# A change to a kernel

A Trainium2 kernel in Tile. Each change is traced through the code before it is run; then its result is given, and at the end why.

## The inputs

From the reference program:

~~~python
kernel_name = 'mk_cond_seq_d1_seqx_r2_8b4419'
_drawn_inputs = setup_inputs
def setup_inputs(seed: int=0):
    np.random.seed(seed)
    _w = jnp.asarray
    def _rec_inputs():
        import jax
        import jax.numpy as jnp
        _rk = jax.random.key(seed)
        x = -0.0003929 + 0.9999 * jax.random.normal(jax.random.fold_in(_rk, 1), (4, 1024, 512), jnp.float32)
        _lenS = 1024 - jax.random.randint(jax.random.fold_in(_rk, 7), (4,), 0, max(1, 1024 // 4) + 1, jnp.int32)
        _lenS2 = 1024 - jax.random.randint(jax.random.fold_in(_rk, 8), (4,), 0, max(1, 1024 // 4) + 1, jnp.int32)
        cond_256 = -0.0209273 + 1.04763 * jax.random.normal(jax.random.fold_in(_rk, 11), (4, 128), jnp.float32)
        return (x, cond_256)
    x, cond_256 = _rec_inputs()
    def _L0_cond_setup():
        import jax, jax.numpy as jnp
        import numpy as np
        EPS = 1e-06
        def act_quant(x):
            scale = 127.0 / jnp.clip(jnp.max(jnp.abs(x), axis=-1, keepdims=True), 1e-05, None)
            return jnp.clip(jnp.round(x * scale), -128.0, 127.0) / scale
        def weight_quant(w):
            scale = 1.0 / jnp.clip(jnp.mean(jnp.abs(w)), 1e-05, None)
            return jnp.clip(jnp.round(w * scale), -1.0, 1.0) / scale
        key = jax.random.key(seed)
        k0, k1, k2, k3, k4 = jax.random.split(key, 5)
        B, S, D, FF, C = (4, 2048, 512, 2048, 128)
        return {'x': jax.random.normal(k0, (B, S, D), jnp.float32), 'cond': jax.random.normal(k1, (B, C), jnp.float32), 'norm_w': jax.random.normal(k2, (D, C), jnp.float32) * 0.02, 'up_w': jax.random.normal(k3, (2 * FF, D), jnp.float32) * 0.02, 'down_w': jax.random.normal(k4, (D, FF), jnp.float32) * 0.02}
    _L0_cond_all = _L0_cond_setup()
    _L0_cond_in = {k: v for k, v in _L0_cond_all.items() if k in ('norm_w', 'up_w', 'down_w')}
    del _L0_cond_all
    return {'x': x, 'cond_256': cond_256, 'L0_cond_norm_w': _L0_cond_in['norm_w'], 'L0_cond_up_w': _L0_cond_in['up_w'], 'L0_cond_down_w': _L0_cond_in['down_w']}
def setup_inputs(seed=0):
    import zlib
    import numpy as np
    out = dict(_drawn_inputs(seed))
    spreads = {}
    factors = {}
    for name, (base, spread) in spreads.items():
        noise = np.random.default_rng([zlib.crc32(name.encode()), seed]).standard_normal(out[name].shape)
        drawn = base * np.exp(spread * noise) if base else spread * noise
        out[name] = jnp.asarray(drawn.astype(out[name].dtype))
    for name, factor in factors.items():
        out[name] = (out[name] * factor).astype(out[name].dtype)
    return out
~~~

## The kernel

This version passes the check below. Parts that the changes do not touch are left out, as marked.

~~~python
from contextlib import ExitStack
import concourse.bass as bass
import concourse.tile as tile
from concourse import bass_isa, mybir
from concourse.masks import make_identity
from concourse._compat import with_exitstack
F32 = mybir.dt.float32
F16 = mybir.dt.float16
BF16 = mybir.dt.bfloat16
I32 = mybir.dt.int32
AF = mybir.ActivationFunctionType
ALU = mybir.AluOpType
AX = mybir.AxisListType
PSUM = bass.MemoryType.PSUM
P = 128
EXPONENT = 0x7F800000
MAGIC = 1.5 * 2.0**23
EPS = 1e-6
W_UP = 2.0**12
X_UP = 2.0**8
C_ALL = 7
SX = {0: 0, 1: 1, 4: 2, 5: 3, 6: 4}
SY = {3: 0, 2: 1}
@with_exitstack
def glu_quant_kernel(
    ctx: ExitStack,
    tc: tile.TileContext,
    x: bass.AP,
    cond: bass.AP,
    norm_w: bass.AP,
    up_w: bass.AP,
    down_w: bass.AP,
    out: bass.AP,
):
    nc = tc.nc
    PE, ACT, DVE, POOL, SP = nc.tensor, nc.scalar, nc.vector, nc.gpsimd, nc.sync
    B, S, D = x.shape
    C = cond.shape[1]
    FF = down_w.shape[1]
    TOK = 512
    HALF = D // 2
    NA = TOK // P
    NK = D // P
    NJ = FF // P
    xf = x.flatten_outer_dims()
    of = out.flatten_outer_dims()
    xv = xf.rearrange("(b h a r) d -> b a r h d", b=B, h=2, a=NA)
    G = P // B
    cpool = ctx.enter_context(tc.tile_pool(name="const", bufs=1))
    sm = ctx.enter_context(tc.tile_pool(name="small", bufs=2))
    wpool = ctx.enter_context(tc.tile_pool(name="work", bufs=2))
    psum = ctx.enter_context(tc.tile_pool(name="psum", bufs=2, space=PSUM))
    ident = cpool.tile([P, P], F32, name="ident")
    make_identity(nc, ident)
    neghalf = cpool.tile([P, 4], F32, name="neghalf")
    DVE.memset(neghalf, -0.5)
    one = cpool.tile([P, 1], F32, name="one")
    DVE.memset(one, 1.0)
    ones = one.to_broadcast([P, P])
    R = cpool.tile([P, 2, NA * 2048], F32, name="R")
    M_AT = NA * C_ALL * HALF
    NSLOT = NJ + 2
    H = cpool.tile([P, NSLOT, 2, TOK], F32, name="H")
    wd = cpool.tile([P, NJ, D], BF16, name="wd")
    SXY = cpool.tile([P, 2, 7, 2, HALF], F16, name="SXY")
    s_dram = tc.dram_tile([NJ, P, 7 * 2 * HALF], F16, name="s_dram")
    rows_dram = tc.dram_tile([P, D], F32, name="rows_dram")
    def t_view(b):
        v = R[:, b % 2].bitcast(F16)[:, : NA * C_ALL * 2 * HALF]
        return v.rearrange("p (a c l k t) -> p a c l k t", a=NA, c=C_ALL, l=2, k=2)
    def q_view(b):
        v = R[:, b % 2].bitcast(BF16)
        return v.rearrange("p (h j t) -> p h j t", h=2, j=NJ)
    def m_view(b, h):
        return R[:, b % 2, M_AT + TOK * h : M_AT + TOK * (h + 1)]
    XP = R[:, 0, 0:4096].bitcast(F16)
    XP = XP.rearrange("p (l k t) -> p l k t", l=2, k=NK)
    S_more = R[:, 0, 4096 : 4096 + 7 * HALF].bitcast(F16).rearrange(
        "p (c w f) -> p c w f", c=7, w=2
    )
    A21 = R[:, 0, 6144 : 6144 + 768].bitcast(F16).rearrange("p (n w f) -> p n w f", n=3, w=2)
    def s_tile(g):
        if g >= NJ:
            return SXY[:, (g + 1) % 2]
        return S_more if g % 3 == 2 else SXY[:, g % 3]
    def h_slots(g, n=1):
        s = g % NSLOT
        return H[:, s : s + n]
    def pow2_floor(t):
        ti = t.bitcast(I32)
        DVE.tensor_scalar(ti, ti, EXPONENT, None, ALU.bitwise_and)
    def bank(tag, bufs, shape=None, name=None):
        return psum.tile(shape or [P, TOK], F32, name=name or tag, tag=tag, bufs=bufs)
    def po_bank(name, shape=None):
        return bank("po", 3, shape, name)
    condT = cpool.tile([P, B], F32, name="condT")
    scT = cpool.tile([P, NK, B], F32, name="scT")
    dx = cpool.tile([P, B], F32, name="dx")
    ux = cpool.tile([P, B], F32, name="ux")
    nw = R[:, 1, 0:512].rearrange("p (k c) -> p k c", k=NK)
    nwT = R[:, 1, 512:1024]
    cg = R[:, 1, 1024:1152].rearrange("p (b o) -> p b o", b=B)
    junk = R[:, 1, 2048:4096].rearrange("p (n d) -> p n d", d=D)
    cn = sm.tile([B, C], F32, name="cn", bufs=1)
    def cond_load():
        SP.dma_start(out=nw, in_=norm_w.rearrange("(k p) c -> p k c", p=P))
        ACT.dma_start(out=cn, in_=cond)
    def cond_prep():
        pc = bank("E", 2, [P, B], "pc")
        PE.transpose(pc, cn, ident[:B, :B])
        DVE.tensor_copy(condT, pc)
        pt = bank("E", 2, [P, D], "pt")
        for k in range(NK):
            PE.transpose(pt[:, k * P : (k + 1) * P], nw[:, k, :], ident)
        DVE.tensor_copy(nwT, pt)
        pq = bank("A", 2, [P, NK, B], "pq")
        for k in range(NK):
            PE.matmul(pq[:, k, :], nwT[:, k * P : (k + 1) * P], condT, start=True, stop=True)
        DVE.tensor_scalar(scT, pq, 1.0, None, ALU.add)
    def cond_range():
        mx = sm.tile([P, B], F32, name="mx", bufs=1)
        DVE.tensor_reduce(
            mx, scT.rearrange("p k b -> p b k"), AX.X, ALU.max, apply_absolute_value=True
        )
        pm = bank("A", 2, [B, P], "pm")
        PE.transpose(pm, mx, ident)
        d4 = sm.tile([B, 1], F32, name="d4", bufs=1)
        DVE.tensor_reduce(d4, pm, AX.X, ALU.max)
        DVE.tensor_scalar(d4, d4, 1e-30, None, ALU.max)
        pow2_floor(d4)
        dg = sm.tile([B, B], F32, name="dg", bufs=1)
        DVE.tensor_scalar(dg, ident[:B, :B], d4, 1.0 / X_UP, ALU.mult, ALU.mult)
        pd = bank("A", 2, [P, B], "pd")
        PE.matmul(pd, ones[:B, :], dg, start=True, stop=True)
        DVE.tensor_copy(dx, pd)
        DVE.reciprocal(ux, dx)
        DVE.tensor_scalar(scT[:, :, 0], scT[:, :, 0], ux[:, 0:1], None, ALU.mult)
    def cond_rows():
        DVE.tensor_copy(cg, condT.rearrange("p (b o) -> p b o", o=1).to_broadcast([P, B, G]))
        pq = po_bank("pq_rows")
        PE.matmul(pq, cg.rearrange("p b o -> p (b o)"), nwT, start=True, stop=True)
        rows = junk[:, 0]
        DVE.tensor_scalar(rows, pq, 1.0, None, ALU.add)
        SP.dma_start(out=rows_dram, in_=rows)
    def cond_load_scale(b):
        sc = wpool.tile([P, D], F32, name=f"sc_{b}", tag="sc", bufs=1)
        for n in range(P // G):
            SP.dma_start(out=sc[n * G : (n + 1) * G, :], in_=rows_dram[b * G : (b + 1) * G, :])
        return sc
    def cond_bring(b, sc):
        DVE.tensor_scalar(sc, sc, ux[:, b : b + 1], None, ALU.mult)
    sw = cpool.tile([P, NJ, 2], F32, name="sw")
    sg0 = sm.tile([P, NJ, 2], F32, name="sg_0", tag="sg")
    up_v = up_w.rearrange("(t j p) d -> j p t d", t=2, p=P)
    W_SLOT = {1: 12, 2: 13, 0: 14}
    iv = {}
    pw = {}
    def wn(j):
        return H[:, W_SLOT[j % 3]]
    def wf(j):
        return H[:, 15 + j % 2].rearrange("p t (n f) -> p (t n) f", n=2)
    sf = H[:, 17].rearrange("p t (n f) -> p (t n) f", n=2)
    def w_load(j):
        for t in (1, 0):
            SP.dma_start(out=wn(j)[:, t], in_=up_v[j][:, t])
    def w_range(j):
        am = sm.tile([P, 2], F32, name=f"wam_{j}", tag="wam")
        DVE.tensor_reduce(am, wn(j), AX.X, ALU.max, apply_absolute_value=True)
        DVE.tensor_scalar(am, am, 1e-30, None, ALU.max)
        pow2_floor(am)
        DVE.tensor_scalar(sw[:, j, :], am, 1.0 / W_UP, None, ALU.mult)
        iv[j] = sm.tile([P, 2], F32, name=f"iv_{j}", tag="iv", bufs=3)
        DVE.reciprocal(iv[j], sw[:, j, :])
        DVE.tensor_scalar(sg0[:, j, :], sw[:, j, :], dx[:, 0:1], None, ALU.mult)
    def w_scale(j):
        for t in (1, 0):
            w = wn(j)[:, t]
            POOL.tensor_scalar(w, w, iv[j][:, t : t + 1], 1.0, ALU.mult, ALU.mult)
    def w_turn(j, banks=None):
        pw[j] = banks or [po_bank(f"pw_{j}_{t}") for t in (1, 0)]
        for n, t in enumerate((1, 0)):
            for k in range(NK):
                PE.transpose(
                    pw[j][n][:, k * P : (k + 1) * P], wn(j)[:, t, k * P : (k + 1) * P], ident
                )
    def a_parts(j):
        s = s_tile(j)
        return s[:, 0:2], A21[:, j % 3], s[:, 5]
    def w_high(j):
        gate, a21, a22 = a_parts(j)
        g, v = (p.rearrange("p (n f) -> p n f", n=2) for p in pw[j])
        ACT.copy(gate[:, :, 0], g)
        ACT.copy(a21[:, 0], v[:, 0])
        ACT.copy(a22[:, 0], v[:, 1])
    def w_low(j):
        gate, a21, a22 = a_parts(j)
        g, v = (p.rearrange("p (n f) -> p n f", n=2) for p in pw[j])
        DVE.tensor_tensor(gate[:, :, 1], g, gate[:, :, 0], ALU.subtract)
        DVE.tensor_tensor(a21[:, 1], v[:, 0], a21[:, 0], ALU.subtract)
        DVE.tensor_tensor(a22[:, 1], v[:, 1], a22[:, 0], ALU.subtract)
    def w_evac(j):
        for n in range(2):
            ACT.copy(wf(j)[:, 2 * n : 2 * n + 2].rearrange("p n f -> p (n f)"), pw[j][n])
    def s_sums(j):
        a11, a12, a21, a22 = (wf(j)[:, n] for n in range(4))
        POOL.tensor_tensor(sf[:, 0], a21, a22, ALU.add)
        POOL.tensor_tensor(sf[:, 2], a11, a21, ALU.subtract)
        POOL.tensor_tensor(sf[:, 1], sf[:, 0], a11, ALU.subtract)
        POOL.tensor_tensor(sf[:, 3], a12, sf[:, 1], ALU.subtract)
    def s_parts(j):
        s = s_tile(j)
        return (s[:, 2:5], sf[:, 0:3]), (s[:, 6:7], sf[:, 3:4])
    def s_high(j):
        for s, f in s_parts(j):
            ACT.copy(s[:, :, 0], f)
    def s_low(j, eng):
        for s, f in s_parts(j):
            eng.tensor_tensor(s[:, :, 1], f, s[:, :, 0], ALU.subtract)
    def s_spill(j):
        SP.dma_start(out=s_dram[j], in_=s_tile(j).rearrange("p c w f -> p (c w f)"))
    CUT = 5 * 2 * HALF
    def s_load_x(g):
        s = s_tile(g)[:, 0:5].rearrange("p c w f -> p (c w f)")
        SP.dma_start(out=s, in_=s_dram[g % NJ, :, :CUT])
    def s_load_y(g):
        s = s_tile(g)[:, 5:7].rearrange("p c w f -> p (c w f)")
        SP.dma_start(out=s, in_=s_dram[g % NJ, :, CUT:])
    wmean = cpool.tile([P, 1], F32, name="wmean")
    wsc = cpool.tile([P, 1], F32, name="wsc")
    wsum = cpool.tile([P, 2 * NK], F32, name="wsum")
    HF = FF // 2
    ND = 2 * NK
    def d_part(n):
        return R[:, 1, n * HF : (n + 1) * HF]
    def d_load(n):
        c, u = n // 2, n % 2
        SP.dma_start(out=d_part(n), in_=down_w[c * P : (c + 1) * P, u * HF : (u + 1) * HF])
    def d_sum(n):
        jk = wpool.tile([P, HF], BF16, name=f"djk_{n}", tag="gm", bufs=1)
        ACT.activation(jk, d_part(n), AF.Abs, accum_out=wsum[:, n : n + 1])
    def d_total():
        part = sm.tile([P, 1], F32, name="wpart", bufs=1)
        DVE.tensor_reduce(part, wsum, AX.X, ALU.add)
        pm = po_bank("pmean", [P, 1])
        PE.matmul(pm, ones, part, start=True, stop=True)
        DVE.tensor_scalar(wmean, pm, 1.0 / (D * FF), 1e-5, ALU.mult, ALU.max)
        DVE.reciprocal(wsc, wmean)
    def d_round(n):
        dn = d_part(n)
        DVE.tensor_scalar(dn, dn, wsc, 1.0, ALU.mult, ALU.min)
        DVE.tensor_scalar(dn, dn, -1.0, MAGIC, ALU.max, ALU.add)
    def d_put(n):
        c, u = n // 2, n % 2
        tn = wpool.tile([P, HF], BF16, name=f"tn_{n}", tag="gm", bufs=1)
        ACT.activation(tn, d_part(n), AF.Copy, bias=-MAGIC)
        SP.dma_start_transpose(wd[:, u * NJ // 2 : (u + 1) * NJ // 2, c * P : (c + 1) * P], tn)
    def rsqrt(ssq, rs):
        DVE.tensor_scalar(ssq, ssq, 1.0 / D, EPS, ALU.mult, ALU.add)
        POOL.tensor_tensor(rs, ssq, neghalf[:, : rs.shape[-1]], ALU.pow)
    class Tokens:
        def __init__(self, b, a, at=None, nx_at=None):
            self.b, self.a = b, a
            if at is None:
                self.xn = wpool.tile([P, 2, D], F32, name=f"xn_{b}_{a}", tag="xn", bufs=1)
                self.xt = wpool.tile([P, 4, HALF], F32, name=f"xt_{b}_{a}", tag="xt", bufs=1)
            else:
                v = h_slots(at, 2)
                self.xn = v[:, 0]
                self.xt = v[:, 1].rearrange("p h (n d) -> p (h n) d", n=2)
            self.nx_at = nx_at
        def load(self):
            SP.dma_start(out=self.xn, in_=xv[self.b, self.a])
        def norm(self):
            b, a = self.b, self.a
            jk = self.xt.rearrange("p (h n) d -> p h (n d)", h=2)
            ssq = sm.tile([P, 2], F32, name=f"ssq_{b}_{a}", tag="ssq")
            self.rs = sm.tile([P, 2], F32, name=f"rs_{b}_{a}", tag="rs")
            for h in range(2):
                ACT.activation(
                    jk[:, h], self.xn[:, h], AF.Square, accum_out=ssq[:, h : h + 1]
                )
            rsqrt(ssq, self.rs)
        def scale(self, sc):
            xn, xt = self.xn, self.xt
            for h in range(2):
                if self.b == 1:
                    r = self.rs[:, h : h + 1]
                    DVE.scalar_tensor_tensor(xn[:, h], xn[:, h], r, sc, ALU.mult, ALU.mult)
                    continue
                ACT.activation(xn[:, h], xn[:, h], AF.Copy, scale=self.rs[:, h : h + 1])
                POOL.tensor_tensor(xn[:, h], xn[:, h], sc, ALU.mult)
            if self.b > 1:
                self.sums()
        def sums(self):
            xn, xt = self.xn, self.xt
            b11, b21 = xn[:, 0, :HALF], xn[:, 0, HALF:]
            b12, b22 = xn[:, 1, :HALF], xn[:, 1, HALF:]
            POOL.tensor_tensor(xt[:, 3], b22, b12, ALU.subtract)
            POOL.tensor_tensor(xt[:, 1], b12, b11, ALU.subtract)
            POOL.tensor_tensor(xt[:, 2], xt[:, 3], b11, ALU.add)
            POOL.tensor_tensor(xt[:, 0], b21, xt[:, 2], ALU.subtract)
        def parts(self):
            nx = self.nx
            return [
                (nx[:, 0:2], self.xn[:, 0].rearrange("p (c d) -> p c d", c=2)),
                (nx[:, 2:3], self.xn[:, 1:2, HALF:]),
                (nx[:, 3:7], self.xt),
            ]
        def high(self):
            if self.nx_at is None:
                self.nx = wpool.tile(
                    [P, C_ALL, 2, HALF], F16, name=f"nx_{self.b}_{self.a}", tag="nx", bufs=1
                )
            else:
                v = h_slots(self.nx_at, 2).bitcast(F16).rearrange("p s h t -> p (s h t)")
                self.nx = v[:, : C_ALL * 2 * HALF].rearrange(
                    "p (c l d) -> p c l d", c=C_ALL, l=2
                )
            for n, f in self.parts():
                ACT.copy(n[:, :, 0], f)
        def low(self, eng):
            for n, f in self.parts():
                eng.tensor_tensor(n[:, :, 1], f, n[:, :, 0], ALU.subtract)
        def turn(self):
            SP.dma_start_transpose(
                t_view(self.b)[:, self.a].rearrange("p c l k t -> p (c l k) t"),
                self.nx.rearrange("p c l d -> p (c l d)"),
            )
    TERMS = [(w, 1 - w, k) for w in (1, 0) for k in range(2)] + [(0, 0, k) for k in range(2)]
    def product(c, g, ps, start, stop):
        s = s_tile(g)[:, SX[c] if c in SX else 5 + SY[c]]
        s = s.rearrange("p w (k f) -> p w k f", k=2)
        tv = t_view(g // NJ)
        o = ps.rearrange("p (a t) -> p a t", t=P)
        for n, (w, l, k) in enumerate(TERMS):
            PE.matmul(
                o, s[:, w, k, :], tv[:, :, c, l, k, :],
                start=start and n == 0, stop=stop and n == len(TERMS) - 1,
                skip_group_check=True,
            )
    def plain(j, t, h, ps):
        gate, a21, a22 = a_parts(j)
        a = [gate[:, 0], gate[:, 1]] if t else [a21, a22]
        a = [v.rearrange("p w (k f) -> p w k f", k=2) for v in a]
        terms = [(w, 1 - w, k) for k in range(NK) for w in (1, 0)]
        high = [(0, 0, k) for k in range(NK)]
        terms = high + terms if j == 0 else terms + high
        for n, (w, l, k) in enumerate(terms):
            PE.matmul(
                ps, a[k // 2][:, w, k % 2, :], XP[:, l, k, h * TOK : (h + 1) * TOK],
                start=n == 0, stop=n == len(terms) - 1,
            )
    sg = {0: sg0}
    def gains(b):
        sg[b] = sm.tile([P, NJ, 2], F32, name=f"sg_{b}", tag="sg")
        DVE.tensor_scalar(sg[b], sw, dx[:, b : b + 1], None, ALU.mult)
    def gain(g, t):
        return sg[g // NJ][:, g % NJ, t : t + 1]
    def h_half(g, h):
        return h_slots(g)[:, 0, h]
    def nothing():
        pass
    def plain_half(j, h, between=nothing):
        pg = bank("A", 2, name=f"pg_{j}_{h}") if h else bank("B", 1, name=f"pg_{j}_{h}")
        plain(j, 1, h, pg)
        t1 = wpool.tile([P, TOK], F32, name=f"g_{j}_{h}", tag="t1")
        ACT.activation(t1, pg, AF.Gelu, scale=gain(j, 1))
        between()
        pv = bank("E", 2, name=f"pv_{j}_{h}")
        plain(j, 0, h, pv)
        DVE.scalar_tensor_tensor(h_half(j, h), pv, gain(j, 0), t1, ALU.mult, ALU.mult)
    live = {}
    def slot(g, x=nothing, y=nothing, z=nothing, middle=nothing, late=nothing):
        up = g < B * NJ
        prev = live.pop(g - 1, None)
        if up:
            cur = live[g] = {}
            cur["A"] = bank("A", 2, name=f"A_{g}")
            product(0, g, cur["A"], True, True)
            pb = bank("B", 1, name=f"B_{g}")
            ACT.copy(pb, cur["A"])
            cur["E"] = bank("E", 2, name=f"E_{g}")
            product(4, g, cur["E"], True, True)
            cur["v"] = wpool.tile([P, TOK], F32, name=f"v_{g}", tag="v")
            ACT.copy(cur["v"], cur["E"])
            product(1, g, pb, False, True)
            cur["t1"] = wpool.tile([P, TOK], F32, name=f"t1_{g}", tag="t1")
            ACT.activation(cur["t1"], pb, AF.Gelu, scale=gain(g, 1))
        if prev:
            product(3, g - 1, prev["A"], False, True)
            DVE.scalar_tensor_tensor(
                h_half(g - 1, 0), prev["A"], gain(g - 1, 0), prev["t1"], ALU.mult, ALU.mult
            )
        x()
        if up:
            product(5, g, cur["A"], False, True)
            cur["t2"] = wpool.tile([P, TOK], F32, name=f"t2_{g}", tag="t2")
# ... lines 398 to 413 left out
    def pair_max(b, i, h):
        v = h_slots(b * NJ + 2 * i, 2)[:, :, h].rearrange("p j t -> p t j")
        m = m_view(b, h)
        if i == 0:
            return [lambda: DVE.tensor_reduce(m, v, AX.X, ALU.max, apply_absolute_value=True)]
        gm = []
        def largest():
            gm.append(wpool.tile([P, TOK], F32, name=f"gm_{b}_{i}_{h}", tag="gm", bufs=1))
            DVE.tensor_reduce(gm[0], v, AX.X, ALU.max, apply_absolute_value=True)
        return [largest, lambda: DVE.tensor_tensor(m, m, gm[0], ALU.max)]
    ready = sm.tile([P, 1], F32, name="ready", bufs=1)
    DVE.memset(ready, 0.0)
    def get_ready():
        POOL.partition_all_reduce(ready, ready, P, bass_isa.ReduceOp.max)
    def am_tile(b):
        return wpool.tile([P, 2 * TOK], F32, name=f"am_{b}", tag="am", bufs=1)
    def token_max(b, h, am):
        c = slice(h * TOK, (h + 1) * TOK)
        POOL.partition_all_reduce(am[:, c], m_view(b, h), P, bass_isa.ReduceOp.max)
    def token_scale(h, am):
        c = slice(h * TOK, (h + 1) * TOK)
        yield 0.5, lambda: DVE.tensor_scalar(
            am[:, c], am[:, c], 1e-5, 1.0 / 127.0, ALU.max, ALU.mult
        )
        def part(n):
            c = slice(n * P, (n + 1) * P)
            return lambda: DVE.reciprocal(am[:, c], am[:, c])
        for n in range(h * NA, (h + 1) * NA):
            yield 0.9, part(n)
    def token_undo(am, dq, h, pd=None):
        n = slice(h * NA, (h + 1) * NA)
        if pd is None:
            pd = po_bank(f"pdq_{h}", [P, NA])
        for a in range(NA):
            c = (h * NA + a) * P
            PE.matmul(
                pd[:, a : a + 1], am[0:1, c : c + P], one[0:1, :], start=True, stop=True
            )
        DVE.reciprocal(dq[:, n], pd)
        DVE.tensor_scalar(dq[:, n], dq[:, n], wmean, None, ALU.mult)
    def grid_of(b, i, h):
        return h_slots(b * NJ + 2 * i, 2)[:, :, h], q_view(b)[:, h, 2 * i : 2 * i + 2]
    def quant_scale(b, i, h, s):
        v, _ = grid_of(b, i, h)
        r = s[:, h * TOK : (h + 1) * TOK].rearrange("p (o t) -> p o t", o=1)
        DVE.tensor_tensor(v, v, r.to_broadcast([P, 2, TOK]), ALU.mult)
    def quant_round(b, i, h):
        v, q = grid_of(b, i, h)
        DVE.tensor_scalar(q, v, MAGIC, MAGIC, ALU.add, ALU.subtract)
    def quant_up(b, i, h):
        v, _ = grid_of(b, i, h)
        ACT.activation(v, v, AF.Copy, bias=MAGIC)
    def quant_down(b, i, h):
        v, q = grid_of(b, i, h)
        ACT.activation(q, v, AF.Copy, bias=-MAGIC)
    def rows_of(b, h, a):
        r = b * S + h * TOK + a * P
        return slice(r, r + P)
    def down_load(b, h, a):
        xr = wpool.tile([P, D], F32, name=f"xr_{b}_{h}_{a}", tag="xr")
        SP.dma_start(out=xr, in_=xf[rows_of(b, h, a), :])
        return xr
    def down_mm(b, h, a, po, js):
        q = q_view(b)
        for j in js:
            PE.matmul(
                po, q[:, h, j, a * P : (a + 1) * P], wd[:, j, :],
                start=j == 0, stop=j == NJ - 1,
            )
    def down_end(b, h, a, po, xr, dq):
        n = h * NA + a
        DVE.scalar_tensor_tensor(xr, po, dq[:, n : n + 1], xr, ALU.mult, ALU.add)
        SP.dma_start(out=of[rows_of(b, h, a), :], in_=xr)
    start_t = sm.tile([P, 1], F32, name="start_t", bufs=1)
    ACT.activation(start_t, neghalf[:, 0:1], AF.Gelu)
    X0 = H[:, 4:8].rearrange("p s h d -> p (s h) d")
    def first_load(h):
        for i in range(2):
            n = 4 * h + 2 * i
            SP.dma_start(
                out=X0[:, n : n + 2],
                in_=xf[n * P : (n + 2) * P, :].rearrange("(s p) d -> p s d", p=P),
            )
    ssq0 = sm.tile([P, 8], F32, name="ssq0", bufs=1)
    rs0 = sm.tile([P, 8], F32, name="rs0", bufs=1)
    def first_sums(n):
        ACT.activation(junk[:, n % 4], X0[:, n], AF.Square, accum_out=ssq0[:, n : n + 1])
        DVE.scalar_tensor_tensor(
            junk[:, (n + 1) % 4], X0[:, n + 1], 1.0, X0[:, n + 1], ALU.mult, ALU.mult,
            accum_out=ssq0[:, n + 1 : n + 2],
        )
    def first_norm(n):
        rsqrt(ssq0[:, n : n + 2], rs0[:, n : n + 2])
    def first_scale(n):
        ACT.activation(X0[:, n], X0[:, n], AF.Copy, scale=rs0[:, n : n + 1])
        POOL.tensor_scalar(
            X0[:, n + 1], X0[:, n + 1], rs0[:, n + 1 : n + 2], 1.0, ALU.mult, ALU.mult
        )
    def first_turn(h, pts):
        for k in range(NK):
            for n in range(NA):
                PE.transpose(
                    pts[k][:, n * P : (n + 1) * P], X0[:, 4 * h + n, k * P : (k + 1) * P], ident
                )
    def first_split(h, k, pt):
        c = slice(h * TOK, (h + 1) * TOK)
        hi = XP[:, 0, k, c]
        ACT.activation(hi, pt, AF.Copy, scale=scT[:, k, 0:1])
        DVE.scalar_tensor_tensor(XP[:, 1, k, c], pt, scT[:, k, 0:1], hi, ALU.mult, ALU.subtract)
    first_load(0)
    cond_load()
    w_load(0)
    first_load(1)
    w_load(1)
    w_load(2)
    cond_prep()
    for n in (0, 2):
        first_sums(n)
        first_norm(n)
    cond_range()
    for n in (0, 2):
        first_scale(n)
    pts = [po_bank(f"ptx_0_{k}") for k in range(3)] + [bank("B", 1, name="ptx_0_3")]
    first_turn(0, pts)
    w_range(0)
    w_scale(0)
    w_turn(0, [bank("E", 2, name=f"pw_0_{t}") for t in (1, 0)])
    for k in range(NK):
        first_split(0, k, pts[k])
        if k == 1:
            w_high(0)
    w_low(0)
    for n in (4, 6):
        first_sums(n)
        first_norm(n)
    for n in (4, 6):
        first_scale(n)
    w_range(1)
    w_scale(1)
    def first_slots():
        pts = [po_bank(f"ptx_1_{k}") for k in range(3)] + [bank("B", 1, name="ptx_1_3")]
        first_turn(1, pts)
        w_evac(0)
        for k in range(NK):
            first_split(1, k, pts[k])
        w_turn(1)
        w_high(1)
        w_low(1)
        w_evac(1)
        w_range(2)
        w_scale(2)
        cond_rows()
    D_LOAD = {0: (4, 5), 1: (6, 7), 2: (0, 1), 3: (2, 3)}
    D_SUM = {1: (4, 5), 2: (6, 7), 3: (0, 1), 4: (2, 3)}
    D_ROUND = {5 + n: n for n in range(ND)}
    PAIRS = {3: [(0, 0), (0, 1)], 4: [(1, 0), (1, 1)], 14: [(6, 0), (6, 1)]}
    for n in range(8):
        PAIRS[6 + n] = [(2 + n // 2, n % 2)]
    TOKENS = {6: 0, 8: 1, 10: 2, 12: 3}
    toks = {}
    def first_batch(j, sc):
        if j == 0:
            w_load(3)
        elif j + 4 < NJ:
            w_load(j + 4)
        for n in D_LOAD.get(j, ()):
            d_load(n)
        if j in TOKENS:
            t = toks[j] = toks[j + 1] = Tokens(1, TOKENS[j])
            t.load()
        if j - 2 in TOKENS:
            toks[j - 2].turn()
        t = toks.get(j)
        odd = t is not None and j not in TOKENS
        if j and j + 1 < NJ:
            s_sums(j + 1)
        if odd:
            t.sums()
        if j and j + 3 < NJ:
            w_range(j + 3)
            w_scale(j + 3)
        plain_half(j, 0)
        if j == 0:
            first_slots()
            w_load(4)
        for i, h in PAIRS.get(j, ()):
            for f in pair_max(0, i, h):
                f()
        if j and j + 1 < NJ:
            s_high(j + 1)
            s_low(j + 1, POOL)
            s_spill(j + 1)
        if j + 2 < NJ:
            w_turn(j + 2)
            w_high(j + 2)
            w_low(j + 2)
            if j:
                w_evac(j + 2)
        plain_half(j, 1)
        if t and not odd:
            t.norm()
        if j == 0:
            w_range(3)
            w_scale(3)
            for n in range(2):
                s_sums(n)
                s_high(n)
                s_low(n, POOL)
                s_spill(n)
            w_evac(2)
        if t and not odd:
            t.scale(sc)
        for n in D_SUM.get(j, ()):
            d_sum(n)
        if j == 4:
            d_total()
        if j - 1 in D_ROUND:
            d_put(D_ROUND[j - 1])
        if odd:
            t.high()
            t.low(DVE)
        if j in D_ROUND:
            d_round(D_ROUND[j])
        if j in (NJ - 3, NJ - 1):
            s_load_x(NJ + (j - NJ + 3) // 2)
            s_load_y(NJ + (j - NJ + 3) // 2)
    first_batch(0, None)
    ctx.enter_context(tc.manual_schedule())
    for j in range(1, NJ):
        if j == 4:
            sc = cond_load_scale(1)
            cond_bring(1, sc)
        first_batch(j, sc if j >= 4 else None)
    PIECES = [
        (0, 0), (0, 1), (1, 0), (1, 1), (2, 0), (3, 0), (4, 0), (5, 0), (6, 0), (2, 1), (7, 0),
        (3, 1), (4, 1), (5, 1), (6, 1), (7, 1),
    ]
    BY_VECTOR = {(0, 0), (0, 1), (1, 0), (4, 0), (6, 0), (7, 0), (7, 1)}
    DOWN = {7: 1, 8: 1, 9: 1, 10: 1, 11: 2, 12: 2}
    SLOT_US = 9.07
    TILE_US = 3.45
    OWN_US = 3.0
    class Filler:
        def __init__(self):
            self.items = []
        def add(self, slot, cost, f, due=None):
            self.items.append((slot, cost, f, due))
        def run(self, now, budget):
            n = 0
            while n < len(self.items):
                slot, cost, f, due = self.items[n]
                assert due is None or now <= due, (now, due)
                if slot > now or (cost > budget and due != now):
                    n += 1
                    if slot <= now:
# ... lines 669 to 672 left out
                f(now)
            return budget
    AFTER = {"x": "y", "y": "z"}
    def after(now, n=1):
        j, p = now
        for _ in range(n):
            j, p = (j, AFTER[p]) if p in AFTER else (j + 1, "x")
        return j, p
    def add_pair(dve, act, b, i, h, at, then=None):
        steps = pair_max(b, i, h)
        for n, f in enumerate(steps):
            def go(now, f=f, last=n == len(steps) - 1):
                f()
                if last and then:
                    then(now)
            dve.add(at, 1.25 if n == 0 else 0.72, go)
    def add_pieces(dve, act, b, s, pieces, at):
        for i, h in pieces:
            slot = min(2 * i + 2, 6 if h == 0 else 8)
            def go(now, i=i, h=h, slot=slot):
                quant_scale(b, i, h, s)
                if (i, h) in BY_VECTOR:
                    quant_round(b, i, h)
                else:
                    act.add(after(now), 1.05, lambda now: quant_up(b, i, h), (slot, "y"))
                    act.add(after(now), 1.05, lambda now: quant_down(b, i, h), (slot, "y"))
            cost = 1.29 + (0.8 if (i, h) in BY_VECTOR else 0)
            dve.add(at, cost, go, (slot, "z" if (i, h) in BY_VECTOR else "x"))
    state = {}
    for b in range(1, B):
        dve, act = Filler(), Filler()
        gains(b)
        am = am_tile(b - 1)
        dq = state[b - 1] = sm.tile([P, 2 * NA], F32, name=f"dq_{b}", tag="dq")
# ... lines 707 to 732 left out
                def make(a=a, at=at, nx_at=nx_at, b=b):
                    toks[a] = Tokens(b + 1, a, at, nx_at)
                    toks[a].load()
# ... lines 736 to 757 left out
            def run(p):
                nonlocal left
                for f, _ in steps.get((j, p), ()):
                    f()
                if p == "x":
                    cap = min(left, 3.9 - mine["x"][0] - (0 if downs else mine["y"][0]))
                    left -= cap - dve.run((j, p), cap)
                elif p == "z":
                    left = dve.run((j, p), left)
                if p != "z":
                    act.run((j, p), act_left[p] - mine[p][1])
            def middle():
                for h, a in downs:
                    pos.append(po_bank(f"po_{b}_{h}_{a}"))
                    down_mm(b - 1, h, a, pos[-1], range(NJ))
            def late():
                for (h, a), xr, po in zip(downs, xrs, pos):
                    down_end(b - 1, h, a, po, xr, dq)
# ... lines 776 to 789 left out
    am = am_tile(b)
    dq = sm.tile([P, 2 * NA], F32, name="dq_end", tag="dq")
    last = NJ // 2 - 1
    old = [(n // NA, n % NA) for n in range(2 * NA)]
    XO = SXY.rearrange("p s c w f -> p (s c w f)").bitcast(F32)
    OLD_AT = {2: 1792, 3: 2304, 4: 2816, 5: 0, 6: 512}
    old_x = {}
    def old_load(n):
        if n in OLD_AT:
            xr = XO[:, OLD_AT[n] : OLD_AT[n] + D]
            SP.dma_start(out=xr, in_=xf[rows_of(b - 1, *old[n]), :])
        else:
            xr = down_load(b - 1, *old[n])
        old_x[n] = xr
    def old_tile(n):
        h, a = old[n]
        name = f"po_{b}_{h}_{a}"
        po = bank({3: "E", 5: "A", 7: "E"}[n], 2, name=name) if n in (3, 5, 7) else po_bank(name)
        down_mm(b - 1, h, a, po, range(NJ))
        return lambda: down_end(b - 1, h, a, po, old_x[n], state[b - 1])
# ... lines 810 to 812 left out
    def half_max(h):
        for f in pair_max(b, last, h):
            f()
        token_max(b, h, am)
    def first_half():
        half_max(0)
        ends.append(old_tile(1))
    slot(B * NJ, x=first_half, z=lambda: half_max(1))
    def half_steps(h):
        for _, f in token_scale(h, am):
            yield f
        for i in range(NJ // 2):
            yield lambda i=i: quant_scale(b, i, h, am)
            if i % 3 == 2:
                yield lambda i=i: quant_round(b, i, h)
            else:
                def rounds(i=i):
                    quant_up(b, i, h)
                    quant_down(b, i, h)
                yield rounds
    XR = R[:, (b - 1) % 2, 0 : 2 * NA * D].rearrange("p (n d) -> p n d", d=D)
    def last_loads():
        for n in range(2 * NA):
            SP.dma_start(out=XR[:, n], in_=xf[rows_of(b, n // NA, n % NA), :])
# ... lines 837 to 873 left out
_INS = ["x", "cond_256", "L0_cond_norm_w", "L0_cond_up_w", "L0_cond_down_w"]
_OUTS = [((4, 1024, 512), "float32")]
def kernel(**inputs):
# ... lines 877 to 883 left out
    for name in _INS:
        a = _np.ascontiguousarray(inputs[name])
        arrays[f"in_{name}_dram"] = a
        args.append(nc.dram_tensor(f"in_{name}_dram", a.shape, _mybir.dt.from_np(a.dtype), kind="ExternalInput").ap())
    for i, (shape, dtype) in enumerate(_OUTS):
        dt = _mybir.dt.from_np(_np.dtype(dtype))
        args.append(nc.dram_tensor(f"out_{i}_dram", shape, dt, kind="ExternalOutput").ap())
# ... lines 891 to 896 left out
~~~

## The check

Each version is built for the chip and then run in the instruction-level simulator with its race detector on. The run must end, and the outputs must be finite and agree with the reference within bounds. A version can fail by a data race, a semaphore race, a deadlock, NaN or inf, wrong values, a read of memory that it has not written, or a refusal by the build. The simulator fills memory that was never written with NaN and refuses most reads of bytes that still belong to an earlier tile. Tile gives a tile its slot at its first write; tiles of one tag take their slots in the order in which the code first writes them, while other ready work may be reordered; a deadlock over slots is found when the kernel is built.

## Change 1, to the kernel above

~~~diff
--- before.py
+++ after.py
@@ -51,7 +51,6 @@
     wpool = ctx.enter_context(tc.tile_pool(name="work", bufs=2))
     psum = ctx.enter_context(tc.tile_pool(name="psum", bufs=2, space=PSUM))
     ident = cpool.tile([P, P], F32, name="ident")
-    make_identity(nc, ident)
     neghalf = cpool.tile([P, 4], F32, name="neghalf")
     DVE.memset(neghalf, -0.5)
     one = cpool.tile([P, 1], F32, name="one")
@@ -64,6 +63,14 @@
     wd = cpool.tile([P, NJ, D], BF16, name="wd")
     SXY = cpool.tile([P, 2, 7, 2, HALF], F16, name="SXY")
     s_dram = tc.dram_tile([NJ, P, 7 * 2 * HALF], F16, name="s_dram")
+    eye_dram = tc.dram_tile([P * (P + 1)], F32, name="eye_dram")
+    eye = H[:, 8, 0, : P + 1]
+    DVE.memset(eye, 0.0)
+    DVE.memset(eye[:, 0:1], 1.0)
+    warm = H[:, 9, 0].bitcast(F16)[:, :TOK]
+    DVE.memset(warm, 0.0)
+    ACT.dma_start(out=eye_dram.rearrange("(p c) -> p c", p=P), in_=eye)
+    ACT.dma_start(out=ident, in_=eye_dram[: P * P].rearrange("(p c) -> p c", p=P))
     rows_dram = tc.dram_tile([P, D], F32, name="rows_dram")
     def t_view(b):
         v = R[:, b % 2].bitcast(F16)[:, : NA * C_ALL * 2 * HALF]
@@ -104,7 +111,7 @@
     cn = sm.tile([B, C], F32, name="cn", bufs=1)
     def cond_load():
         SP.dma_start(out=nw, in_=norm_w.rearrange("(k p) c -> p k c", p=P))
-        ACT.dma_start(out=cn, in_=cond)
+        SP.dma_start(out=cn, in_=cond)
     def cond_prep():
         pc = bank("E", 2, [P, B], "pc")
         PE.transpose(pc, cn, ident[:B, :B])
@@ -112,18 +119,21 @@
         pt = bank("E", 2, [P, D], "pt")
         for k in range(NK):
             PE.transpose(pt[:, k * P : (k + 1) * P], nw[:, k, :], ident)
-        DVE.tensor_copy(nwT, pt)
+        ACT.copy(nwT, pt)
+    def cond_scale():
         pq = bank("A", 2, [P, NK, B], "pq")
         for k in range(NK):
             PE.matmul(pq[:, k, :], nwT[:, k * P : (k + 1) * P], condT, start=True, stop=True)
         DVE.tensor_scalar(scT, pq, 1.0, None, ALU.add)
-    def cond_range():
+    def cond_largest():
         mx = sm.tile([P, B], F32, name="mx", bufs=1)
         DVE.tensor_reduce(
             mx, scT.rearrange("p k b -> p b k"), AX.X, ALU.max, apply_absolute_value=True
         )
         pm = bank("A", 2, [B, P], "pm")
         PE.transpose(pm, mx, ident)
+        return pm
+    def cond_range(pm):
         d4 = sm.tile([B, 1], F32, name="d4", bufs=1)
         DVE.tensor_reduce(d4, pm, AX.X, ALU.max)
         DVE.tensor_scalar(d4, d4, 1e-30, None, ALU.max)
@@ -163,22 +173,27 @@
     def w_load(j):
         for t in (1, 0):
             SP.dma_start(out=wn(j)[:, t], in_=up_v[j][:, t])
-    def w_range(j):
-        am = sm.tile([P, 2], F32, name=f"wam_{j}", tag="wam")
-        DVE.tensor_reduce(am, wn(j), AX.X, ALU.max, apply_absolute_value=True)
+    def w_range(j, t0=0, t1=2):
+        t = slice(t0, t1)
+        am = sm.tile([P, 2], F32, name=f"wam_{j}_{t0}", tag="wam")[:, t]
+        DVE.tensor_reduce(am, wn(j)[:, t], AX.X, ALU.max, apply_absolute_value=True)
         DVE.tensor_scalar(am, am, 1e-30, None, ALU.max)
         pow2_floor(am)
-        DVE.tensor_scalar(sw[:, j, :], am, 1.0 / W_UP, None, ALU.mult)
-        iv[j] = sm.tile([P, 2], F32, name=f"iv_{j}", tag="iv", bufs=3)
-        DVE.reciprocal(iv[j], sw[:, j, :])
+        DVE.tensor_scalar(sw[:, j, t], am, 1.0 / W_UP, None, ALU.mult)
+        if j not in iv:
+            iv[j] = sm.tile([P, 2], F32, name=f"iv_{j}", tag="iv", bufs=3)
+        DVE.reciprocal(iv[j][:, t], sw[:, j, t])
+    def w_gain(j):
         DVE.tensor_scalar(sg0[:, j, :], sw[:, j, :], dx[:, 0:1], None, ALU.mult)
-    def w_scale(j):
-        for t in (1, 0):
+    def w_scale(j, ts=(1, 0), eng=POOL):
+        for t in ts:
             w = wn(j)[:, t]
-            POOL.tensor_scalar(w, w, iv[j][:, t : t + 1], 1.0, ALU.mult, ALU.mult)
-    def w_turn(j, banks=None):
-        pw[j] = banks or [po_bank(f"pw_{j}_{t}") for t in (1, 0)]
-        for n, t in enumerate((1, 0)):
+            eng.tensor_scalar(w, w, iv[j][:, t : t + 1], 1.0, ALU.mult, ALU.mult)
+    def w_turn(j, banks=None, ts=(1, 0)):
+        if j not in pw:
+            pw[j] = banks or [po_bank(f"pw_{j}_{t}") for t in (1, 0)]
+        for t in ts:
+            n = 1 - t
             for k in range(NK):
                 PE.transpose(
                     pw[j][n][:, k * P : (k + 1) * P], wn(j)[:, t, k * P : (k + 1) * P], ident
@@ -186,18 +201,22 @@
     def a_parts(j):
         s = s_tile(j)
         return s[:, 0:2], A21[:, j % 3], s[:, 5]
-    def w_high(j):
+    def w_high(j, ts=(1, 0)):
         gate, a21, a22 = a_parts(j)
         g, v = (p.rearrange("p (n f) -> p n f", n=2) for p in pw[j])
-        ACT.copy(gate[:, :, 0], g)
-        ACT.copy(a21[:, 0], v[:, 0])
-        ACT.copy(a22[:, 0], v[:, 1])
-    def w_low(j):
+        if 1 in ts:
+            ACT.copy(gate[:, :, 0], g)
+        if 0 in ts:
+            ACT.copy(a21[:, 0], v[:, 0])
+            ACT.copy(a22[:, 0], v[:, 1])
+    def w_low(j, ts=(1, 0)):
         gate, a21, a22 = a_parts(j)
         g, v = (p.rearrange("p (n f) -> p n f", n=2) for p in pw[j])
-        DVE.tensor_tensor(gate[:, :, 1], g, gate[:, :, 0], ALU.subtract)
-        DVE.tensor_tensor(a21[:, 1], v[:, 0], a21[:, 0], ALU.subtract)
-        DVE.tensor_tensor(a22[:, 1], v[:, 1], a22[:, 0], ALU.subtract)
+        if 1 in ts:
+            DVE.tensor_tensor(gate[:, :, 1], g, gate[:, :, 0], ALU.subtract)
+        if 0 in ts:
+            DVE.tensor_tensor(a21[:, 1], v[:, 0], a21[:, 0], ALU.subtract)
+            DVE.tensor_tensor(a22[:, 1], v[:, 1], a22[:, 0], ALU.subtract)
     def w_evac(j):
         for n in range(2):
             ACT.copy(wf(j)[:, 2 * n : 2 * n + 2].rearrange("p n f -> p (n f)"), pw[j][n])
@@ -344,7 +363,7 @@
         a = [v.rearrange("p w (k f) -> p w k f", k=2) for v in a]
         terms = [(w, 1 - w, k) for k in range(NK) for w in (1, 0)]
         high = [(0, 0, k) for k in range(NK)]
-        terms = high + terms if j == 0 else terms + high
+        terms = high + terms if j < 2 else terms + high
         for n, (w, l, k) in enumerate(terms):
             PE.matmul(
                 ps, a[k // 2][:, w, k % 2, :], XP[:, l, k, h * TOK : (h + 1) * TOK],
@@ -484,16 +503,15 @@
         n = h * NA + a
         DVE.scalar_tensor_tensor(xr, po, dq[:, n : n + 1], xr, ALU.mult, ALU.add)
         SP.dma_start(out=of[rows_of(b, h, a), :], in_=xr)
+    ctx.enter_context(tc.manual_schedule())
     start_t = sm.tile([P, 1], F32, name="start_t", bufs=1)
     ACT.activation(start_t, neghalf[:, 0:1], AF.Gelu)
     X0 = H[:, 4:8].rearrange("p s h d -> p (s h) d")
-    def first_load(h):
-        for i in range(2):
-            n = 4 * h + 2 * i
-            SP.dma_start(
-                out=X0[:, n : n + 2],
-                in_=xf[n * P : (n + 2) * P, :].rearrange("(s p) d -> p s d", p=P),
-            )
+    def first_load(n):
+        SP.dma_start(
+            out=X0[:, n : n + 2],
+            in_=xf[n * P : (n + 2) * P, :].rearrange("(s p) d -> p s d", p=P),
+        )
     ssq0 = sm.tile([P, 8], F32, name="ssq0", bufs=1)
     rs0 = sm.tile([P, 8], F32, name="rs0", bufs=1)
     def first_sums(n):
@@ -502,67 +520,105 @@
             junk[:, (n + 1) % 4], X0[:, n + 1], 1.0, X0[:, n + 1], ALU.mult, ALU.mult,
             accum_out=ssq0[:, n + 1 : n + 2],
         )
-    def first_norm(n):
-        rsqrt(ssq0[:, n : n + 2], rs0[:, n : n + 2])
-    def first_scale(n):
-        ACT.activation(X0[:, n], X0[:, n], AF.Copy, scale=rs0[:, n : n + 1])
-        POOL.tensor_scalar(
-            X0[:, n + 1], X0[:, n + 1], rs0[:, n + 1 : n + 2], 1.0, ALU.mult, ALU.mult
+    def rsqrt_newton(t, y):
+        z = sm.tile([P, NA], F32, name="newton", bufs=1)
+        DVE.tensor_scalar(t, t, 1.0 / D, EPS, ALU.mult, ALU.add)
+        DVE.tensor_scalar(
+            y.bitcast(I32), t.bitcast(I32), 0x7FFFFFFF, 1, ALU.bitwise_xor, ALU.logical_shift_right
         )
-    def first_turn(h, pts):
+        DVE.tensor_scalar(y, y, 1.31 * 2.0**62, None, ALU.mult)
+        for _ in range(3):
+            DVE.tensor_tensor(z, y, y, ALU.mult)
+            DVE.scalar_tensor_tensor(z, z, -0.5, t, ALU.mult, ALU.mult)
+            DVE.scalar_tensor_tensor(y, z, 1.5, y, ALU.add, ALU.mult)
+    def first_scale(n, eng):
+        r = rs0[:, n : n + 1]
+        if eng is ACT:
+            ACT.activation(X0[:, n], X0[:, n], AF.Copy, scale=r)
+        else:
+            eng.tensor_scalar(X0[:, n], X0[:, n], r, 1.0, ALU.mult, ALU.mult)
+    def first_turn(n, pts):
         for k in range(NK):
-            for n in range(NA):
-                PE.transpose(
-                    pts[k][:, n * P : (n + 1) * P], X0[:, 4 * h + n, k * P : (k + 1) * P], ident
-                )
-    def first_split(h, k, pt):
+            c = (n % NA) * P
+            PE.transpose(pts[k][:, c : c + P], X0[:, n, k * P : (k + 1) * P], ident)
+    def first_high(h, k, pt):
         c = slice(h * TOK, (h + 1) * TOK)
-        hi = XP[:, 0, k, c]
-        ACT.activation(hi, pt, AF.Copy, scale=scT[:, k, 0:1])
-        DVE.scalar_tensor_tensor(XP[:, 1, k, c], pt, scT[:, k, 0:1], hi, ALU.mult, ALU.subtract)
+        ACT.activation(XP[:, 0, k, c], pt, AF.Copy, scale=scT[:, k, 0:1])
+    def first_low(h, k, pt):
+        c = slice(h * TOK, (h + 1) * TOK)
+        DVE.scalar_tensor_tensor(
+            XP[:, 1, k, c], pt, scT[:, k, 0:1], XP[:, 0, k, c], ALU.mult, ALU.subtract
+        )
+    def keep_warm(n):
+        pz = bank("A", 2, name="pz")
+        for i in range(n):
+            PE.matmul(pz, warm[:, :P], warm, start=True, stop=True)
     first_load(0)
     cond_load()
+    first_load(2)
     w_load(0)
-    first_load(1)
+    first_load(4)
     w_load(1)
+    first_load(6)
     w_load(2)
-    cond_prep()
+    keep_warm(10)
     for n in (0, 2):
         first_sums(n)
-        first_norm(n)
-    cond_range()
-    for n in (0, 2):
-        first_scale(n)
-    pts = [po_bank(f"ptx_0_{k}") for k in range(3)] + [bank("B", 1, name="ptx_0_3")]
-    first_turn(0, pts)
-    w_range(0)
-    w_scale(0)
-    w_turn(0, [bank("E", 2, name=f"pw_0_{t}") for t in (1, 0)])
-    for k in range(NK):
-        first_split(0, k, pts[k])
-        if k == 1:
-            w_high(0)
-    w_low(0)
+    cond_prep()
+    keep_warm(2)
+    rsqrt_newton(ssq0[:, 0:4], rs0[:, 0:4])
+    cond_scale()
+    keep_warm(2)
+    pm = cond_largest()
+    ptx = [po_bank(f"ptx_0_{k}") for k in range(3)] + [bank("B", 1, name="ptx_0_3")]
+    w_range(0, 1, 2)
+    for n in range(NA):
+        first_scale(n, ACT)
+    cond_range(pm)
+    for n in range(NA):
+        first_turn(n, ptx)
+    w_scale(0, (1,), DVE)
+    w_turn(0, [bank("E", 2, name=f"pw_0_{t}") for t in (1, 0)], (1,))
+    first_high(0, 0, ptx[0])
+    w_high(0, (1,))
+    w_low(0, (1,))
+    first_low(0, 0, ptx[0])
+    w_range(0, 0, 1)
+    w_scale(0, (0,))
+    w_gain(0)
+    for k in range(1, NK):
+        first_high(0, k, ptx[k])
+        first_low(0, k, ptx[k])
+    w_turn(0, ts=(0,))
+    w_high(0, (0,))
+    w_low(0, (0,))
+    w_range(1)
+    w_gain(1)
+    w_scale(1)
     for n in (4, 6):
         first_sums(n)
-        first_norm(n)
-    for n in (4, 6):
-        first_scale(n)
-    w_range(1)
-    w_scale(1)
-    def first_slots():
-        pts = [po_bank(f"ptx_1_{k}") for k in range(3)] + [bank("B", 1, name="ptx_1_3")]
-        first_turn(1, pts)
-        w_evac(0)
-        for k in range(NK):
-            first_split(1, k, pts[k])
-        w_turn(1)
-        w_high(1)
-        w_low(1)
-        w_evac(1)
-        w_range(2)
-        w_scale(2)
-        cond_rows()
+    w_evac(0)
+    plain_half(0, 0)
+    rsqrt(ssq0[:, 4:8], rs0[:, 4:8])
+    for n in range(4, 8):
+        first_scale(n, ACT if n % 2 else POOL)
+    w_turn(1)
+    w_high(1)
+    w_low(1)
+    w_evac(1)
+    w_load(3)
+    plain_half(1, 0)
+    ptx = [po_bank(f"ptx_1_{k}") for k in range(3)] + [bank("B", 1, name="ptx_1_3")]
+    for n in range(NA, 2 * NA):
+        first_turn(n, ptx)
+    for k in range(NK):
+        first_high(1, k, ptx[k])
+        first_low(1, k, ptx[k])
+    w_load(4)
+    w_range(2)
+    w_gain(2)
+    w_scale(2)
+    plain_half(0, 1)
     D_LOAD = {0: (4, 5), 1: (6, 7), 2: (0, 1), 3: (2, 3)}
     D_SUM = {1: (4, 5), 2: (6, 7), 3: (0, 1), 4: (2, 3)}
     D_ROUND = {5 + n: n for n in range(ND)}
@@ -572,9 +628,7 @@
     TOKENS = {6: 0, 8: 1, 10: 2, 12: 3}
     toks = {}
     def first_batch(j, sc):
-        if j == 0:
-            w_load(3)
-        elif j + 4 < NJ:
+        if j + 4 < NJ:
             w_load(j + 4)
         for n in D_LOAD.get(j, ()):
             d_load(n)
@@ -585,21 +639,19 @@
             toks[j - 2].turn()
         t = toks.get(j)
         odd = t is not None and j not in TOKENS
-        if j and j + 1 < NJ:
+        if j + 1 < NJ:
             s_sums(j + 1)
         if odd:
             t.sums()
-        if j and j + 3 < NJ:
+        if j + 3 < NJ:
             w_range(j + 3)
+            w_gain(j + 3)
             w_scale(j + 3)
         plain_half(j, 0)
-        if j == 0:
-            first_slots()
-            w_load(4)
         for i, h in PAIRS.get(j, ()):
             for f in pair_max(0, i, h):
                 f()
-        if j and j + 1 < NJ:
+        if j + 1 < NJ:
             s_high(j + 1)
             s_low(j + 1, POOL)
             s_spill(j + 1)
@@ -607,26 +659,16 @@
             w_turn(j + 2)
             w_high(j + 2)
             w_low(j + 2)
-            if j:
-                w_evac(j + 2)
+            w_evac(j + 2)
         plain_half(j, 1)
+        if j == 5:
+            d_total()
         if t and not odd:
             t.norm()
-        if j == 0:
-            w_range(3)
-            w_scale(3)
-            for n in range(2):
-                s_sums(n)
-                s_high(n)
-                s_low(n, POOL)
-                s_spill(n)
-            w_evac(2)
         if t and not odd:
             t.scale(sc)
         for n in D_SUM.get(j, ()):
             d_sum(n)
-        if j == 4:
-            d_total()
         if j - 1 in D_ROUND:
             d_put(D_ROUND[j - 1])
         if odd:
@@ -637,9 +679,33 @@
         if j in (NJ - 3, NJ - 1):
             s_load_x(NJ + (j - NJ + 3) // 2)
             s_load_y(NJ + (j - NJ + 3) // 2)
-    first_batch(0, None)
-    ctx.enter_context(tc.manual_schedule())
-    for j in range(1, NJ):
+    for n in D_LOAD[0] + D_LOAD[1]:
+        d_load(n)
+    s_sums(0)
+    s_high(0)
+    s_low(0, POOL)
+    s_spill(0)
+    cond_rows()
+    w_turn(2)
+    w_high(2)
+    w_low(2)
+    plain_half(1, 1)
+    w_load(5)
+    w_range(3)
+    w_gain(3)
+    w_scale(3)
+    s_sums(1)
+    s_high(1)
+    s_low(1, POOL)
+    s_spill(1)
+    w_evac(2)
+    w_turn(3)
+    w_high(3)
+    w_low(3)
+    w_evac(3)
+    for n in D_SUM[1]:
+        d_sum(n)
+    for j in range(2, NJ):
         if j == 4:
             sc = cond_load_scale(1)
             cond_bring(1, sc)
~~~

### Trace

1. Hunks in the diff's order:
   - `make_identity` is removed. `eye_dram` is added, with `eye` in H slot 8, `warm` in H slot 9, and two ACT DMAs that build `ident`.
   - `cn` is now loaded from SP.
   - `cond_prep` copies `nwT` on ACT. `cond_scale`, `cond_largest` and `cond_range(pm)` are split out (tag A).
   - `w_range` takes a range of t, `w_gain` is split out, and `w_scale`, `w_turn`, `w_high` and `w_low` take `ts`.
   - `plain` puts the high terms first for j < 2.
   - `manual_schedule` is entered earlier. `first_load`, `rsqrt_newton`, `first_scale`, `first_turn`, `first_high`, `first_low` and `keep_warm` are rewritten or new.
   - The prologue is rewritten over the tags po, A, B and E.
   - `first_batch` loses its j == 0 cases, and `d_total` moves to j == 5.
   - The calls `first_batch(0)` and `first_batch(1)` are replaced by straight-line code, and the loop starts at `range(2, NJ)`.

2. Identity. `eye` is [128, 129] with ones in column 0, so the ones land at flat offsets 129p in 16512 floats. Reading the first 16384 as rows of 128 puts offset 129p = 128p + p at (p, p). That is the identity. The second DMA reads what the first wrote. The Trainium skill's DMA page says one queue does not order such a pair, so a semaphore wait is required; Tile derives it from the write and read of the `eye_dram` tile. H slots 8 and 9 are next written as `h_half(8)` and `h_half(9)`, long after, through the same tile H.

3. `warm` is 512 fp16 columns, memset to 0 before use. `pz` is one [128, 512] bank, every matmul has start=True, and nobody reads it. The A tags run pz, pz, pq, pz, pm, pd over two buffers. Each earlier user ends before the next-but-one first writes: pq is read by `cond_scale`, pm by `cond_range`. No cycle arises.

4. `rsqrt_newton`. For t = 1.0, 0x3F800000 xor 0x7FFFFFFF = 0x407FFFFF, and shifted right by 1 it is 0x203FFFFF, about 1.5 · 2^-63. Times 1.31 · 2^62 gives about 0.98. Each round forms z = y², then -0.5·z·t, then (z + 1.5)·y, which is Newton's step. Slices are 4 wide on both sides. Both integer ops are bitwise, which that engine performs on raw bits. The values are sound.

5. Split helpers. `w_turn(0, [E, E], (1,))` stores `pw[0] = [gate bank, value bank]`. With n = 1 - t, t = 1 goes to bank 0 and t = 0 to bank 1, as before. `w_range(0, 1, 2)` writes `sw[:, 0, 1]` and `w_range(0, 0, 1)` writes `sw[:, 0, 0]`. `iv[0]` is created once. `w_gain(0)` follows both and follows `dx`. This holds.

6. Banks of tag po in the prologue: ptx_0 (three) are released after `first_low`; pw_1 (two) is released by `w_evac(1)`; ptx_1 (three); pq_rows; pw_2 (two), with `w_evac(2)` before `w_turn(3)`. Three buffers are enough in this order. B passes from ptx_0_3 to pg_0_0, then pg_1_0, then ptx_1_3, each reader preceding the next writer.

7. The weight blocks in H: `w_load(3)` reuses slot 14 after `w_turn(0)`, `w_load(4)` slot 12 after `w_turn(1)`, `w_load(5)` slot 13 after `w_turn(2)`. Also `wf(2)` = H 15 is written after `s_sums(0)`, and `wf(3)` = H 16 after `s_sums(1)`. None overwrites a live block.

8. Which jobs did the removed `first_batch(1)` do, and does the prologue do each of them? Previously j = 1 ran: `w_load(5)`, `d_load(6, 7)`, `s_sums(2)`, `w_range(4)`, `w_scale(4)`, both `plain_half(1, ·)`, `s_high/s_low/s_spill(2)`, `w_turn(3)` with its evacuation, and `d_sum(4, 5)`. The new straight-line code has `w_load(5)`, both d_load pairs, `plain_half(1, 0)` and `(1, 1)`, `w_turn(3)` with `w_high`, `w_low` and `w_evac(3)`, and `D_SUM[1]`. Its `w_range` calls are for 0, 1, 2 and 3, and its `s_sums` calls for 0 and 1.

9. Does the loop supply index 4? At j = 2, `if j + 3 < NJ: w_range(j + 3)` gives w_range(5), w_gain(5), w_scale(5). At j = 3 it is 6, at j = 12 it is 15, and from j = 13 it is skipped. So `w_range(4)`, `w_gain(4)` and `w_scale(4)` are never called.

10. Does it supply s index 2? At j = 2, `s_sums(j + 1)` is s_sums(3), and the last, at j = 14, is s_sums(15). `s_sums(2)` and `s_spill(2)` are never called. `w_evac(2)` fills H 15, and `w_evac(4)` at j = 2 overwrites it unread. `s_dram[2]` has no writer.

11. Readers of the missing bytes. At j = 2 `w_turn(4)` transposes `wn(4)`, loaded but unscaled: finite, with no fault of its own. At j = 4, `plain_half(4, 0)` runs `ACT.activation(t1, pg, AF.Gelu, scale=gain(4, 1))`, where `gain` is `sg[0][:, 4, 1:2]`, that is `sg0[:, 4, 1]`. The only writer of `sg0[:, 4, :]` is `w_gain(4)`. `sg0` is the first tile of tag `sg`, and no memset covers it. The read therefore meets bytes never written, on every schedule.

12. Later readers: `scalar_tensor_tensor` with `gain(4, 0)` in the same half; `gains(b)`, which reads all of `sw` including the unwritten `sw[:, 4]`; and the load of `s_dram[2]` for g = 18 (its call falls outside the printed lines, but `s_load_x(g)` indexes g % NJ). Each would fail alone.

13. Could the unprinted lines of `first_batch` or `run` hold the call? `first_batch` is printed whole once the diff is applied, and `plain_half(4, 0)` comes before any use of the omitted slot code. Nothing printed closes the gap.

14. Weighing. The identity, the Newton step, the banks and the split helpers hold. The unrolled second batch drops `w_range/w_gain/w_scale(4)` and the whole s path of block 2. The first certain consequence is the Gelu at j = 4 taking its scale from `sg0[:, 4, 1]`, never written. The simulator's NaN fill would show through the same read, so a NaN report is the near alternative; the read itself is met first. The forecast is a read of unwritten memory.

Verdict before the run: it reads memory that it has not written, or goes out of bounds (chance of passing: 3 in 100).

### Result

The version read memory that it had not written, or went out of bounds.

~~~text
RuntimeError: Attempt to read data for sbuf tensor sg_0_92 (id: 19) accessed memory that's uninitialized
~~~

## Trying a fix

Steps 9 and 11 found it: the message's `sg_0_92` is likely `sg0`, whose block 4 column is unwritten when `plain_half(4, 0)` reads it. The patch supplies block 4's range, gain and scale, plus step 10's missing block 2 sums and spill, between `w_evac(2)` and `w_turn(3)`.

~~~diff
--- before.py
+++ after.py
@@ -700,4 +700,11 @@
     s_spill(1)
     w_evac(2)
+    s_sums(2)
+    w_range(4)
+    w_gain(4)
+    w_scale(4)
+    s_high(2)
+    s_low(2, POOL)
+    s_spill(2)
     w_turn(3)
     w_high(3)
~~~

Every column of `sw` and `sg0` then has a writer, `wn(4)` is scaled before `w_turn(4)`, and `s_dram[2]` is filled. `s_sums(2)` follows the evacuation into `wf(2)` and precedes `w_evac(4)`; `s_spill(2)` precedes `w_high(5)`. No PSUM bank is added, and `iv_4` takes the place of `iv_1`, already used up. The remaining risk is a fault in the new prologue that the first one hid, such as the integer seed of `rsqrt_newton`; it looks small. Chance of passing: 88 in 100.

The patched version passed the check.

The run confirms that the seven added lines are enough for the check; the patched version was not run on a chip. The patch cures the fault by restoring the lost work. It undoes no line of the change; `s_high(2)` stands ahead of `w_high(3)` on ACT, as it did in the old trip j = 1. By the code, the lines could also stand after `w_evac(3)`, before the loop (not run). The four s lines were not tested alone.

## Why change 1 failed

The rule comes from the message and the check's text: bytes must be written before they are read. Before the change, the trip j = 1 of `first_batch` protected these lines: its look-ahead calls wrote block 4's range and gain and spilled block 2. A chip would be harmed (not run): by the code, block 4 would be scaled by whatever `sg0` held.

The trace in hindsight. The forecast before the run of the change was right. Steps 8 and 9 decided it, by listing the jobs of the old trip j = 1 and finding index 4 in neither the prologue nor the loop; step 11 followed it to the first reader. The message settles the doubt of step 14: the checker stopped on an uninitialized read, not on a NaN further on. The second fault, in steps 10 and 12, the missing spill of block 2, was not reached by the failing run; the patched version does not have it, since it adds `s_sums(2)` through `s_spill(2)`. That each later reader "would fail alone" is not run, and the call for g = 18 lies in left-out lines, as step 12 says.

To carry over. When the first trips of a software-pipelined loop are unrolled by hand, list for each look-ahead call (here j + 1 to j + 4; the gaps were at j + 1 and j + 3) the indices that the prologue covers and the first index that the loop covers, and check that they meet without a gap.
